# A change to a kernel

A Trainium2 kernel in raw Bass. Each change is traced through the code before it is run; then its result is given, and at the end why.

## The inputs

The reference program's inputs, by name, type and shape:

~~~text
x: float32 [8, 256, 512]
ctx_2048: float32 [8, 256, 512]
g_xattn: float32 [2]
g_ffn: float32 [2]
L0_xattn_w: float32 [512]
L0_xattn_u: float32 [512]
L0_ffn_W1: float32 [2048, 512]
L0_ffn_W2: float32 [512, 2048]
L0_ffn_W3: float32 [2048, 512]
L1_xattn_time_decay: float32 [512]
L1_xattn_time_first: float32 [512]
L1_ffn_gate_w: float32 [8, 512]
L1_ffn_w1: float32 [8, 1024, 512]
L1_ffn_w2: float32 [8, 512, 1024]
L1_ffn_w3: float32 [8, 1024, 512]
~~~

## The kernel

This version passes the check below. Parts that the changes do not touch are left out, as marked.

~~~python
from contextlib import ExitStack
import concourse.bass as bass
from concourse import mybir
F32 = mybir.dt.float32
F16 = mybir.dt.float16
I32 = mybir.dt.int32
ALU = mybir.AluOpType
ACT = mybir.ActivationFunctionType
AX = mybir.AxisListType.X
P = 128
BATCH, T, D = 8, 256, 512
TOK = BATCH * T
NT = 512
NG = TOK // NT
NB = NT // T
C = D // P
W = C * NT
H = 2048
J = H // P
E, I = 8, 1024
IC = I // P
TILES = NT // P
# ... lines 23 to 27 left out
SLOTS = 2 * TOK // P + E - 1
SPARE = (SLOTS - 2 * TOK // P) * P
LIST = E * TOK + SPARE + P
EXPERT = 2 * C * I + IC * D
# ... lines 32 to 38 stand in the diff
    if _g + 1 < NG:
        BRANCHES.append(("pre", _g + 1))
    if _g >= 1:
        BRANCHES.append(("post", _g - 1))
BRANCHES.append(("post", NG - 1))
NORMS = [(k, g, i) for k, g in BRANCHES for i in range(2 if k == "pre" else 1)]
BESIDE = [[("pre", 1, "sums")], [("pre", 1, "norm")], [("pre", 1, "exps"), ("post", -2, "rank")], [("pre", 1, "scan")],
          [("pre", 1, "den")], [("pre", 1, "mix")], [("pre", 1, "sums2")], [("pre", 1, "norm2")],
# ... lines 47 to 54 stand in the diff
    return BRANCHES.index((kind, g))
def norm_index(kind, g, i):
    return NORMS.index((kind, g, i))
# ... lines 58 to 65 stand in the diff
    with ctx:
        def sb(name, shape, dt):
            return ctx.enter_context(nc.sbuf_tensor(name, shape, dt))
        def sem(name):
            return ctx.enter_context(nc.semaphore(name))
        xn_rows = nc.dram_tensor("xn_rows", (TOK + P, D), F32).ap()
        e16 = nc.dram_tensor("e16", (NU * P, 2 * U), F16).ap()
        row_list = nc.dram_tensor("row_list", (LIST, 2), I32).ap()
        weights = sb("weights", [P, 2 * EXPERT], F32)
        w16 = weights[:, :].bitcast(F16)
        n1 = 2 * C * H
        w1s = w16[:, 0:n1].rearrange("p (s c h) -> p s c h", s=2, c=C)
        w3s = w16[:, n1:2 * n1].rearrange("p (s c h) -> p s c h", s=2, c=C)
        w2s = w16[:, 2 * n1:2 * n1 + 2 * J * D].rearrange("p (s j d) -> p s j d", s=2, j=J)
        X = sb("X", [P, 3, C, NT], F32)
        V = sb("V", [P, W], F32)
        K = sb("K", [P, W], F32)
        E1 = sb("E1", [P, W], F32)
        E2 = sb("E2", [P, W], F32)
        SPs = sb("SPs", [P, W], F32)
        SQs = sb("SQs", [P, W], F32)
        xs = sb("xs", [P, 2, 2, C, NT], F16)
# ... lines 88 to 100 left out
        hads = sb("hads", [P, 2, P], F16)
        onesm = sb("onesm", [P, P], F32)
# ... lines 103 to 105 left out
        gw = sb("gw", [P, C, E], F32)
        gsum = sb("gsum", [P, E], F32)
# ... lines 108 to 122 left out
        sl = sb("sl", [P, 4, SLOTS + 1], F32)
        sle = work[:, 0:(SLOTS + 1) * E].rearrange("p (s e) -> p s e", e=E)
        table = sb("table", [P, 4, SLOTS + 1], I32)
        idxt = sb("idxt", [P, 2, 2], I32)
        outl = sb("outl", [P, 2, 2], I32)
        starts = sb("starts", [P, E], I32)
        PS = ctx.enter_context(nc.psum_tensor("PS", [P, 8, NT], F32))
# ... lines 130 to 136 stand in the diff
            lg_done tr_done xt_done raw_done tvar_done tr0_done xn_done x3_out xn_out d_done ex_done
            asg_done rank_done pos_done scat_done cum_done count_done table_done
            idx_in rows_in xT_done xT_used xTl_done up_done act_done slot_down aT_done aT_used aTl_done unit_hi unit_lo
            y_ready gathers g1_done sil_done sig_steps vchain achain gchain""".split()
# ... lines 141 to 147 stand in the diff
        row_s = [sem(f"rows_in{n}") for n in range(2)]
        ysto = [sem(f"y_store{n}") for n in range(2)]
        out_s = [sem(f"out_in{n}") for n in range(2)]
        entry_w = entry[:, :, :, :].bitcast(F32)
        outl_w = outl[:, :, :].bitcast(F32)
        xg = lambda g: X[:, g % 3, :, :].rearrange("p c n -> p (c n)")
        ch = lambda t, c: t[:, c * NT:(c + 1) * NT]
        seq = lambda t: t[:, :].rearrange("p (a t) -> p a t", t=T)
        later = lambda t: seq(t)[:, :, 1:T]
        before = lambda t: seq(t)[:, :, 0:T - 1]
        wide = lambda t: t.rearrange("p (o n) -> p o n", o=1).to_broadcast([P, C, NT])
        cn = lambda t: t.rearrange("p (c n) -> p c n", c=C)
        M_, MSQ, VAR, RS = (E1[:, n * NT:(n + 1) * NT] for n in range(4))
        wstage = work[:, :]
        qstage = [X[:, 1 + n, :, :].rearrange("p c n -> p (c n)") for n in range(2)]
        qtmp = xs[:, 1, :, :, :].rearrange("p a c n -> p (a c n)").bitcast(F32)
        NW, NQ = 2 * C, 4
        def w_dst(u, half):
            return (w1s, w3s)[u // C][:, half, u % C, :]
# ... lines 167 to 169 left out
        CONSTS = [(hads[:, :, :], had), (idn[:, :], ident), (tris[:, :], tri), (ones1[:, :], ones16),
                  (entry[:, :, :, :], tok_id), (ebs[:, :], ebase), (dsc[:, :], desc), (blk[:, :], blocks),
                  (sno[:, :], slot_no), (gw[:, :, :], gate_t)]
        posts_before = lambda b: sum(kind == "post" for kind, _ in BRANCHES[:b])
# ... lines 174 to 181 left out
        def _(sp):
            sp.dma_start(vec[:, :, :], vecs).then_inc(s["hot_in"], 16)
            sp.dma_start(gn[:, :], gains).then_inc(s["hot_in"], 16)
            sp.dma_start(onesm[:, :], ones_mean).then_inc(s["hot_in"], 16)
            sp.dma_start(xg(0), x_cm[0, :, :]).then_inc(x_in[0], 16)
            sp.dma_start(V[:, :], ctx_cm[0, :, :]).then_inc(s["v_in"], 16)
            def load_w(u):
                if u >= 1:
                    sp.wait_ge(s["w_lo"], u)
                sp.dma_start(wstage, (w1t, w3t)[u // C][:, u % C, :]).then_inc(s["w_in"], 16)
            def load_q(u):
                if u >= 2:
                    sp.wait_ge(s["q_lo"], u - 1)
                sp.dma_start(qstage[u % 2], w2t[:, 4 * u:4 * u + 4, :].rearrange("p j d -> p (j d)")).then_inc(q_in[u % 2], 16)
# ... lines 196 to 198 left out
            for t, a in CONSTS:
                sp.dma_start(t, a).then_inc(s["const_in"], 16)
            for item in [x for x in PROLOGUE if isinstance(x, tuple)]:
                if item[0] == "w" and item[1] + 1 < NW:
                    load_w(item[1] + 1)
                if item[0] == "q" and item[1] + 2 < NQ:
                    load_q(item[1] + 2)
            sp.dma_start(row_list.rearrange("(p n) o -> p (n o)", p=P), spare_rows).then_inc(s["spare_in"], 16)
            sp.dma_start(xn_rows[TOK:TOK + P, :], zero_rows).then_inc(s["spare_in"], 16)
            sp.dma_start(out[TOK:TOK + P, :], zero_rows).then_inc(s["spare_in"], 16)
            def load_unit(u, par):
                sp.dma_start(raw[:, par, :], ew[bass.ds(u * P, P), :]).then_inc(unit_in[par], 16)
            def store_unit(u, par):
                sp.wait_ge(s["unit_lo"], u + 1)
                sp.dma_start(e16[bass.ds(u * P, P), :], halves[:, par, :, :].rearrange("p s n -> p (s n)")).then_inc(unit_out[par], 16)
            sp.wait_ge(s["w_lo"], NW)
            load_unit(0, 0)
            load_unit(1, 1)
            with sp.Fori(0, NU // 2 - 1, 1) as m:
                for par in range(2):
                    store_unit(2 * m + par, par)
                    load_unit(2 * m + 2 + par, par)
            for par in range(2):
                store_unit(NU - 2 + par, par)
# ... lines 223 to 239 stand in the diff
            def link(ins):
                chain[0] += 1
                ins.then_inc(s["gchain"], 1)
                gp.wait_ge(s["gchain"], chain[0])
            def butterflies(u):
                a = qstage[u % 2]
                gp.wait_ge(q_in[u % 2], 16 * (u // 2 + 1))
                b4 = qtmp.rearrange("p (b a d) -> p b a d", b=2, a=2)
                a4 = a.rearrange("p (b a d) -> p b a d", b=2, a=2)
                link(gp.tensor_tensor(b4[:, :, 0, :], a4[:, :, 0, :], a4[:, :, 1, :], ADD))
                link(gp.tensor_tensor(b4[:, :, 1, :], a4[:, :, 0, :], a4[:, :, 1, :], SUB))
                link(gp.tensor_tensor(a[:, 0:2 * D], qtmp[:, 0:2 * D], qtmp[:, 2 * D:4 * D], ADD))
                gp.tensor_tensor(a[:, 2 * D:4 * D], qtmp[:, 0:2 * D], qtmp[:, 2 * D:4 * D], SUB).then_inc(s["q_bf"], 1)
                gp.wait_ge(s["q_bf"], u + 1)
            def xsum(kind, g, second):
                b, n = branch_index(kind, g), norm_index(kind, g, int(second))
                if b + second:
# ... lines 257 to 270 stand in the diff
                gp.wait_ge(s["e2_done"], b + 1)
                gp.tensor_tensor(K[:, :], E1[:, :], V[:, :], MUL).then_inc(s["ev1_done"], 1)
                gp.wait_ge(s["q_done"], b + 1)
                gp.wait_ge(s["ev1_done"], b + 1)
                gp.tensor_tensor(E1[:, :], E2[:, :], V[:, :], MUL).then_inc(s["ev2_done"], 1)
            def scatter(g):
                gp.wait_ge(s["spare_in"], 48)
                gp.wait_ge(s["pos_done"], g + 1)
                gp.wait_ge(s["const_in"], 16 * len(CONSTS))
                for i in range(g * TILES, (g + 1) * TILES):
                    for k in range(2):
                        gp.indirect_dma_start(row_list, bass.IndirectOffsetOnAxis(ap=pos[:, k, i:i + 1], axis=0),
                                              entry[:, k, i, :], None).then_inc(s["scat_done"], 16)
# ... lines 284 to 300 stand in the diff
                        run(*step)
            for step in EPILOGUE:
                run(*step)
            gp.wait_ge(s["table_done"], 1)
            gp.wait_ge(s["scat_done"], 16 * 2 * TOK // P)
            gp.wait_ge(s["xn_out"], 16 * NG)
            gp.wait_ge(s["wkv_done"], len(BRANCHES))
            def first_row(i):
                return gp.value_load(table[0:1, 2, bass.ds(i, 1)], min_val=0, max_val=LIST - P)
            def load_list(i, n, par):
                gp.dma_start(idxt[:, par, :], row_list[bass.ds(first_row(i), P), :]).then_inc(idx_s[par], 16)
            def load_out_list(i, par):
                gp.dma_start(outl[:, par, :], row_list[bass.ds(first_row(i), P), :]).then_inc(out_s[par], 16)
            def gather(i, n, par):
                gp.wait_ge(idx_s[par], 16 * n)
                gp.sem_inc(s["gathers"], 1)
                gp.indirect_dma_start(grow[par], None, xn_rows, bass.IndirectOffsetOnAxis(ap=idxt[:, par, 0:1], axis=0)).then_inc(row_s[par], 16)
            def add_out(i, n, par, last=False):
                if not (isinstance(i, int) and i == 0):
# ... lines 320 to 325 left out
                gp.indirect_dma_start(out, bass.IndirectOffsetOnAxis(ap=outl[:, par, 0:1], axis=0), yt[par], None, compute_op=ADD).then_inc(ysto[par], 16)
            gp.wait_ge(s["x3_out"], 16 * NG)
# ... lines 328 to 351 left out
        def _(act):
            chain = [0]
            def link(ins):
                chain[0] += 1
                ins.then_inc(s["achain"], 1)
                act.wait_ge(s["achain"], chain[0])
# ... lines 358 to 368 left out
            def unit_high(u):
                act.wait_ge(unit_in[u % 2], 16 * (u // 2 + 1))
                if u >= 2:
                    act.wait_ge(unit_out[u % 2], 16 * (u // 2))
                act.activation(halves[:, u % 2, 0, :], raw[:, u % 2, :], ACT.Copy, scale=SW).then_inc(s["unit_hi"], 1)
            def w_high(u):
                act.wait_ge(s["w_in"], 16 * (u + 1))
                act.activation(w_dst(u, 0), wstage, ACT.Copy, scale=SW).then_inc(s["w_hi"], 1)
            def q_high(u):
                act.wait_ge(s["q_bf"], u + 1)
                act.activation(q_dst(u, 0), qstage[u % 2], ACT.Copy, scale=SW).then_inc(s["q_hi"], 1)
            def had_high(jj):
                act.wait_ge(s["had_out"], jj + 1)
                for a in range(4):
                    ins = act.activation(w2s[:, 0, 4 * a + jj, :], bank(OUT0 + a), ACT.Copy, scale=float(H) ** -0.5)
                ins.then_inc(s["had_hi"], 1)
            def run(kind, g, step):
                b = branch_index(kind, g)
                layer = 0 if kind == "pre" else 1
                second = step.endswith("2")
                if step in ("sums", "sums2", "norm", "norm2"):
                    n = norm_index(kind, g, int(second))
                if step in ("sums", "sums2"):
                    if second:
                        act.wait_ge(s["wkv_done"], b + 1)
                    else:
                        if b >= 1:
                            act.wait_ge(s["wkv_done"], b)
                        if kind == "pre":
                            act.wait_ge(x_in[g % 3], 16 * (g // 3 + 1))
                        else:
                            act.wait_ge(s["resid_done"], g + 1)
                    act.activation(SPs[:, :], xg(g), ACT.Square).then_inc(s["sq_done"], 1)
                    if second:
                        load_v(b + 1)
                elif step in ("norm", "norm2"):
                    if posts_before(b):
                        act.wait_ge(s["x3_out"], 16 * posts_before(b))
                    act.wait_ge(s["stat_done"], n + 1)
                    act.activation(M_, bank(S0), ACT.Copy)
                    act.activation(MSQ, bank(S0), ACT.Square).then_inc(s["msq_done"], 1)
                    act.wait_ge(s["var_done"], n + 1)
                    link(act.activation(RS, VAR, ACT.Ln, bias=eps[:, 0:1]))
                    act.activation(RS, RS, ACT.Exp, scale=-0.5).then_inc(s["r0_done"], 1)
                elif step == "low":
                    act.wait_ge(s["k_done"], norm_index(kind, g, 1) + 1)
                    if g >= 2:
                        act.wait_ge(s["b_done"], J * (g - 1))
                    act.activation(xs[:, g % 2, 0, :, :].rearrange("p c n -> p (c n)"), K[:, :], ACT.Copy).then_inc(s["xh_done"], 1)
                elif step == "exps":
                    n = norm_index(kind, g, 0)
                    act.wait_ge(s["k_done"], n + 1)
# ... lines 421 to 426 left out
                elif step == "den":
                    act.wait_ge(s["den_done"], b + 1)
                    act.wait_ge(s["ev2_done"], b + 1)
                    link(act.activation(later(E2), later(K), ACT.Ln))
                    act.activation(later(E2), later(E2), ACT.Exp, scale=-1.0).then_inc(s["rec_done"], 1)
                elif step == "rows":
                    load_v(b + 1)
                    for i in range(TILES):
                        act.wait_ge(s["tr_done"], TILES * g + i + 1)
                        act.activation(E1[:, i * D:(i + 1) * D], bank(S0 + i % 2), ACT.Copy).then_inc(s["xt_done"], 1)
                    if g + 3 < NG:
                        act.dma_start(xg(g + 3), x_cm[g + 3, :, :]).then_inc(x_in[g % 3], 16)
                    act.wait_ge(s["xt_done"], TILES * (g + 1))
                    act.dma_start(out[g * NT:(g + 1) * NT, :].rearrange("(i p) d -> p i d", p=P), cn(E1[:, :])).then_inc(s["x3_out"], 16)
                elif step == "gate":
# ... lines 442 to 448 left out
                    act.dma_start(xn_rows[g * NT:(g + 1) * NT, :].rearrange("(i p) d -> p i d", p=P), cn(K[:, :])).then_inc(s["xn_out"], 16)
            def chunk(g, j):
                n = J * g + j
                units = slot_units(g, j)
                unit_high(units[0])
# ... lines 454 to 456 left out
                link(act.activation(sg[:, j % 2, :], bank(ABANK), ACT.Exp, scale=-1.0 / (SW * SX)))
                link(act.activation(sg[:, j % 2, :], sg[:, j % 2, :], ACT.Ln, bias=one[:, 0:1]))
                act.activation(sg[:, j % 2, :], sg[:, j % 2, :], ACT.Exp, scale=-1.0).then_inc(s["sig_done"], 1)
                unit_high(units[1])
                if n >= 2:
# ... lines 462 to 478 stand in the diff
                    for step in steps_beside(g, j):
                        run(*step)
            for step in EPILOGUE:
                run(*step)
            h1 = PS[:, 0:2, :].rearrange("p b n -> p (b n)")
            def block(i, par):
# ... lines 485 to 494 left out
                if not (isinstance(i, int) and i == 0):
                    act.wait_ge(s["slot_down"], i)
                act.activation(aTt[par][:, 0, :, :], aTp, ACT.Copy).then_inc(s["aT_used"], 1)
            act.wait_ge(s["xn_out"], 16 * NG)
# ... lines 499 to 505 left out
        def _(ve):
            chain = [0]
            def link(ins):
                chain[0] += 1
                ins.then_inc(s["vchain"], 1)
                ve.wait_ge(s["vchain"], chain[0])
# ... lines 512 to 515 left out
            for lay in range(2):
                link(ve.tensor_scalar(nm[:, lay, :], vec[:, 1 + 2 * lay, :], 0.0, -1.0, MAXO, MUL))
                link(ve.tensor_tensor(um[:, lay, :], vec[:, 1 + 2 * lay, :], nm[:, lay, :], ADD))
# ... lines 519 to 523 left out
            def newton(r, tmp, var, scale):
                link(ve.tensor_tensor(tmp, r, r, MUL))
                link(ve.scalar_tensor_tensor(tmp, var, EPS, tmp, ADD, MUL))
                link(ve.tensor_scalar(tmp, tmp, -0.5 * scale, 1.5 * scale, MUL, ADD))
                link(ve.tensor_tensor(tmp, tmp, r, MUL))
            def run(kind, g, step):
                b = branch_index(kind, g)
                layer = 0 if kind == "pre" else 1
# ... lines 532 to 558 stand in the diff
                            c = a // NB
                            t = slice(a * T, (a + 1) * T)
                            ins = ve.tensor_tensor_scan(dst[:, t], dec[:, layer, c:c + 1].to_broadcast([P, T]), src[:, t], 0.0, MUL, ADD)
                        last(ins)
# ... lines 563 to 580 stand in the diff
                    ve.scalar_tensor_tensor(xg(g), E1[:, :], sc[:, layer:layer + 1], xg(g), MUL, ADD).then_inc(s["wkv_done"], 1)
                    ve.wait_ge(s["wkv_done"], b + 1)
                elif step == "rows":
                    ve.wait_ge(s["lg_done"], g + 1)
                    ve.tensor_copy(q[0][:, :, :], bank(S1)[:, 0:TILES * E].rearrange("p (i e) -> p i e", e=E)).then_inc(s["raw_done"], 1)
                    for i in range(TILES):
                        ve.wait_ge(s["xt_done"], TILES * g + i + 1)
                        link(ve.bn_stats(st[:, i, :], E1[:, i * D:(i + 1) * D]))
# ... lines 589 to 591 left out
                elif step == "gate":
                    ve.wait_ge(s["tr0_done"], g + 1)
                    newton(rt[:, 0, :], rt[:, 1, :], mv[:, :, 1], 1.0)
                    for i in range(TILES):
                        ins = ve.tensor_scalar(K[:, i * D:(i + 1) * D], E1[:, i * D:(i + 1) * D], mv[:, i, 0:1], rt[:, 1, i:i + 1], SUB, MUL)
                    ins.then_inc(s["xn_done"], 1)
                    wide_e = lambda t: t.rearrange("p (i o) -> p i o", o=1).to_broadcast([P, TILES, E])
                    wide_i = lambda t: t.rearrange("p (o e) -> p o e", o=1).to_broadcast([P, TILES, E])
# ... lines 600 to 610 left out
                    ve.wait_ge(s["const_in"], 16 * len(CONSTS))
# ... lines 612 to 621 left out
                    ve.tensor_tensor(f, oh1, oh2, ADD).then_inc(s["d_done"], 1)
# ... lines 623 to 628 left out
                    for k, (d, keep) in enumerate(((d1, keep1), (d2, keep2))):
                        tt(d, d, keep, MUL)
                        link(ve.tensor_reduce(sm, d, AX, ADD))
                        link(ve.reciprocal(sm, sm))
                        link(ve.tensor_scalar(entry_w[:, k, g * TILES:(g + 1) * TILES, 1], sm, sc[:, 3:4], None, MUL))
                elif step == "rank":
                    ve.wait_ge(s["rank_done"], g + 1)
                    rk = bank(S0)[:, 0:TILES * E].rearrange("p (i e) -> p i e", e=E)
                    wide_i = lambda t: t.rearrange("p (o e) -> p o e", o=1).to_broadcast([P, TILES, E])
                    _, oh1, oh2, _, _, _, _, _, f, tmp = (t[:, :, :] for t in q)
                    link(ve.tensor_tensor(f, rk, wide_i(ebs[:, :]), ADD))
                    for k, oh in enumerate((oh1, oh2)):
                        link(ve.tensor_tensor(tmp, oh, f, MUL))
                        link(ve.tensor_reduce(r4[3][:, :], tmp, AX, ADD))
                        ins = ve.tensor_copy(pos[:, k, g * TILES:(g + 1) * TILES], r4[3][:, :])
                        if k == 0:
# ... lines 645 to 650 stand in the diff
            def chunk(g, j):
                n = J * g + j
                units = slot_units(g, j)
                unit_low(units[0])
                ve.wait_ge(s["sig_done"], n + 1)
                ve.tensor_tensor(sg[:, j % 2, :], bank(ABANK), sg[:, j % 2, :], MUL).then_inc(s["s_done"], 1)
                ve.wait_ge(s["b_done"], n + 1)
                ve.wait_ge(s["s_done"], n + 1)
                ve.scalar_tensor_tensor(sg[:, j % 2, :], sg[:, j % 2, :], SH / (SW * SX) ** 2, bank(BBANK), MUL, MUL).then_inc(s["hid_done"], 1)
# ... lines 660 to 666 stand in the diff
                    ins = ve.scalar_tensor_tensor(X[:, g % 3, c, :], bank(OUT0 + c), sc[:, 2:3], X[:, g % 3, c, :], MUL, ADD)
# ... lines 668 to 692 stand in the diff
                for j in range(J):
                    chunk(g, j)
                    for step in steps_beside(g, j):
                        run(*step)
            resid(NG - 1)
            for step in EPILOGUE:
                run(*step)
            ve.tensor_copy(a16[:, 0, 0, :], cum[:, :]).then_inc(s["cum_done"], 1)
            ve.wait_ge(s["count_done"], 1)
            link(ve.tensor_copy(cnt[:, 0, :], bank(S1)[:, 0:E]))
            wide16 = cnt[:, 0, :].rearrange("p (e o) -> p e o", o=1).to_broadcast([P, E, 16])
            link(ve.tensor_tensor(cmp16[:, :, :], wide16, blk[:, :].rearrange("p (o j) -> p o j", o=1).to_broadcast([P, E, 16]), ALU.is_gt))
            link(ve.tensor_reduce(cnt[:, 1, :], cmp16[:, :, :], AX, ADD))
            link(ve.memset(cnt[:, 3, :], 1.0))
            link(ve.tensor_tensor_scan(cnt[:, 2, :], cnt[:, 3, :], cnt[:, 1, :], 0.0, MUL, ADD))
            link(ve.tensor_scalar(cnt[:, 4, :], cnt[:, 2, :], 1.0, None, ADD))
            link(ve.tensor_copy(starts[:, :], cnt[:, 4, :]))
            sno3 = sno[:, :].rearrange("p (s o) -> p s o", o=1).to_broadcast([P, SLOTS + 1, E])
            cum3 = cnt[:, 2, :].rearrange("p (o e) -> p o e", o=1).to_broadcast([P, SLOTS + 1, E])
            link(ve.tensor_tensor(sle[:, :, :], sno3, cum3, ALU.is_ge))
            link(ve.tensor_reduce(sl[:, 0, :], sle[:, :, :], AX, ADD))
            link(ve.tensor_tensor(sle[:, :, :], sle[:, :, :], cum3, MUL))
            link(ve.tensor_reduce(sl[:, 1, :], sle[:, :, :], AX, MAXO))
            link(ve.tensor_tensor(sl[:, 2, :], sno[:, :], sl[:, 1, :], SUB))
            link(ve.tensor_scalar(sl[:, 2, :], sl[:, 2, :], float(P), None, MUL))
            link(ve.scalar_tensor_tensor(sl[:, 2, :], sl[:, 0, :], float(TOK), sl[:, 2, :], MUL, ADD))
# ... lines 719 to 725 stand in the diff
                link(ve.scalar_tensor_tensor(sl[:, 1, :], sl[:, 0, :], float(e), sl[:, 1, :], ALU.is_equal, ADD))
            link(ve.tensor_scalar(sl[:, 1, :], sl[:, 1, :], float(2 * EXPERT), None, MUL))
            ve.tensor_copy(table[:, 1, :], sl[:, 1, :]).then_inc(s["table_done"], 1)
            h1 = PS[:, 0:2, :].rearrange("p b n -> p (b n)")
            h3 = PS[:, 2:4, :].rearrange("p b n -> p (b n)")
            def hidden(i):
# ... lines 732 to 734 left out
                if not (isinstance(i, int) and i == 0):
                    ve.wait_ge(s["aT_done"], i)
                ve.scalar_tensor_tensor(sil[1], sil[0], SH / (SW * SX) ** 2, h3, MUL, MUL).then_inc(s["act_done"], 1)
            def rows_low(i, par):
                ve.wait_ge(s["xT_used"], i + 1)
                ve.scalar_tensor_tensor(xTt[par][:, 1, :, :], xTp, SX, xTt[par][:, 0, :, :], MUL, SUB).then_inc(s["xTl_done"], 1)
            def hidden_low(i, par):
                ve.wait_ge(s["aT_used"], i + 1)
                ve.tensor_tensor(aTt[par][:, 1, :, :], aTp, aTt[par][:, 0, :, :], SUB).then_inc(s["aTl_done"], 1)
            def evac_y(i, n, par):
                ve.wait_ge(s["slot_down"], i + 2)
                ve.wait_ge(out_s[par], 16 * n)
                ve.tensor_scalar(yt[par], bank(7), outl_w[:, par, 1:2], None, MUL).then_inc(s["y_ready"], 1)
# ... lines 748 to 758 left out
            with ve.Fori(1, (SLOTS - 1) // 2, 1) as m:
# ... lines 760 to 769 left out
        def _(te):
            PAIRS = ((0, 0), (0, 1), (1, 0))
            def run(kind, g, step):
                b = branch_index(kind, g)
                second = step.endswith("2")
# ... lines 775 to 781 stand in the diff
                    te.matmul(bank(S0), onesm[:, :], E2[:, 2 * NT:3 * NT], start=True, stop=True)
                    te.matmul(bank(S1), onesm[:, :], E2[:, 3 * NT:4 * NT], start=True, stop=True).then_inc(s["stat_done"], 1)
                elif step == "rows":
                    te.wait_ge(s["wkv_done"], b + 1)
                    te.wait_ge(s["gw_ready"], 1)
                    xv = X[:, g % 3, :, :]
                    for i in range(TILES):
                        for c in range(C):
                            ins = te.matmul(bank(S1)[:, i * E:(i + 1) * E], xv[:, c, i * P:(i + 1) * P], gw[:, c, :], start=(c == 0), stop=(c == C - 1))
                    ins.then_inc(s["lg_done"], 1)
                    for i in range(TILES):
                        if i == 1:
                            te.wait_ge(s["raw_done"], g + 1)
                        if i >= 2:
                            te.wait_ge(s["xt_done"], TILES * g + i - 1)
                        for c in range(C):
                            ins = te.transpose(bank(S0 + i % 2)[:, c * P:(c + 1) * P], xv[:, c, i * P:(i + 1) * P], idn[:, :])
                        ins.then_inc(s["tr_done"], 1)
                elif step == "rank":
                    te.wait_ge(s["asg_done"], g + 1)
                    te.wait_ge(s["var_done"], norms_taken[0])
                    te.wait_ge(s["xt_done"], TILES * (g + 1))
                    for i in range(TILES):
                        o = bank(S0)[:, i * E:(i + 1) * E]
                        te.matmul(o, tris[:, :], a16[:, 0, i, :], start=True, stop=False)
                        ins = te.matmul(o, ones1[:, :], a16[:, 1, i, :], start=False, stop=True)
                    ins.then_inc(s["rank_done"], 1)
            norms_taken = [0]
            def up(g, j):
                for bk, w, sem_, free in ((ABANK, w1s, "a_done", "s_done"), (BBANK, w3s, "b_done", "hid_done")):
                    if not (isinstance(j, int) and J * g + j == 0):
                        te.wait_ge(s[free], J * g + j)
                    for n, (a, b) in enumerate(PAIRS):
                        for c in range(C):
                            ins = te.matmul(bank(bk), w[:, a, c, bass.ds(j * P, P)], xs[:, g % 2, b, c, :],
                                            start=(n == 0 and c == 0), stop=(n == 2 and c == C - 1))
                    ins.then_inc(s[sem_], 1)
            def down(g, j, par):
                te.wait_ge(s["hl_done"], J * g + j + 1)
                first, last = isinstance(j, int) and j == 0, isinstance(j, int) and j == J - 1
                if first and g >= 1:
                    te.wait_ge(s["resid_done"], g)
                for c in range(C):
                    for n, (a, b) in enumerate(PAIRS):
                        ins = te.matmul(bank(OUT0 + c), w2s[:, a, j, c * P:(c + 1) * P], hs[:, par, b, :],
                                        start=first and n == 0, stop=last and n == 2)
# ... lines 828 to 848 stand in the diff
            for g in range(NG):
                te.wait_ge(s["xs_ready"], g + 1)
                up(g, 0)
                for j in range(1, J):
                    up(g, j)
                    down(g, j - 1, (j - 1) % 2)
                    for step in steps_beside(g, j - 1):
                        run(*step)
                down(g, J - 1, (J - 1) % 2)
                for step in steps_beside(g, J - 1):
                    run(*step)
            for step in EPILOGUE:
                run(*step)
            te.wait_ge(s["cum_done"], 1)
            te.matmul(bank(S1)[:, 0:E], ones1[:, :], a16[:, 0, 0, :], start=True, stop=True).then_inc(s["count_done"], 1)
            te.wait_ge(s["table_done"], 1)
            load = lambda row, i, top: te.value_load(table[0:1, row, bass.ds(i, 1)], min_val=0, max_val=top)
            def rows_t(i, n, par):
                te.wait_ge(row_s[par], 16 * n)
                if not (isinstance(i, int) and i == 0):
                    te.wait_ge(s["xTl_done"], i)
                for c in range(C):
                    ins = te.transpose(bank(4)[:, c * P:(c + 1) * P], grow[par][:, c * P:(c + 1) * P], idn[:, :])
                    if isinstance(i, int) and i == 0 and c == 0:
                        ins.then_inc(s["slot_down"], 1)
                ins.then_inc(s["xT_done"], 1)
            ROWS_FIRST = ((0, 0), (0, 1), (1, 0))
# ... lines 876 to 883 stand in the diff
                    for k, (b, a) in enumerate(ROWS_FIRST):
                        for n in range(2 * I // NT):
                            ins = te.matmul(bank(n), xTt[par][:, b, c, :], weights_of(off, 2 * I // NT * c + n, a),
                                            start=(c == 0 and k == 0), stop=(c == C - 1 and k == 2))
                ins.then_inc(s["up_done"], 1)
            def experts_down(i, par):
                off = load(1, i, 2 * EXPERT)
                te.wait_ge(s["aTl_done"], i + 1)
                te.wait_ge(s["y_ready"], i + 1)
                for c in range(IC):
                    for k, (b, a) in enumerate(ROWS_FIRST):
                        ins = te.matmul(bank(7), aTt[par][:, b, c, :], weights_of(off, 2 * C * I // U + c, a),
                                        start=(c == 0 and k == 0), stop=(c == IC - 1 and k == 2))
                ins.then_inc(s["slot_down"], 1)
            def hidden_t(i):
                te.wait_ge(s["act_done"], i + 2)
                if not (isinstance(i, int) and i == 0):
# ... lines 901 to 916 left out
def kernel(**inputs):
# ... lines 918 to 931 left out
    wide = lambda v, dt: np.broadcast_to(np.asarray(v, dt), (P, len(v)))
# ... lines 933 to 967 left out
~~~

## The check

Each version is built for the chip and then run in the instruction-level simulator with its race detector on. The run must end, and the outputs must be finite and agree with the reference within bounds. A version can fail by a data race, a semaphore race, a deadlock, NaN or inf, wrong values, a read of memory that it has not written, or a refusal by the build. The simulator fills memory that was never written with NaN and refuses most reads of bytes that still belong to an earlier tile.

## Change 1, to the kernel above

~~~diff
--- before.py
+++ after.py
@@ -32,7 +32,8 @@
 U = NT
 EU = EXPERT // U
 NU = E * EU
-SLOT_UNITS = NU // (NG * J)
+CHUNK_UNITS = [4, 3, 2, 3, 3, 2, 4, 3, 4, 3, 2, 3, 3, 2, 4, 3]
+assert NG * sum(CHUNK_UNITS) == NU
 ADD, SUB, MUL, MAXO = ALU.add, ALU.subtract, ALU.mult, ALU.max
 BRANCHES = [("pre", 0)]
 for _g in range(NG):
@@ -47,8 +48,9 @@
           [("pre", 1, "low"), ("post", -1, "sums")], [("post", -1, "norm")], [("post", -1, "exps")],
           [("post", -1, "scan")], [("post", -1, "den")], [("post", -1, "mix")], [("post", -1, "rows")],
           [("post", -1, "gate")]]
-PROLOGUE = ["sums", ("w", 0), "norm", ("q", 0), ("w", 1), "exps", ("q", 1), ("w", 2), "scan", ("w", 3), ("q", 2), "den",
-            ("w", 4), "mix", ("q", 3), ("w", 5), "sums2", ("w", 6), "norm2", ("w", 7), "low"]
+PROLOGUE = ["sums", ("q", 0), "norm", ("q", 1), ("w", 0), "router", ("q", 2), "exps", "scan", ("w", 1), ("w", 2), ("q", 3),
+            "den", ("w", 3), "mix", ("w", 4), ("w", 5), ("h", 0), "next groups", "sums2", ("h", 1), ("w", 6), "norm2",
+            ("h", 2), ("w", 7), "low", ("h", 3)]
 EPILOGUE = [("post", NG - 1, s) for s in ("sums", "norm", "exps")] + [("post", NG - 2, "rank")] + \
            [("post", NG - 1, s) for s in ("scan", "den", "mix", "rows", "gate", "rank")]
 def branch_index(kind, g):
@@ -58,8 +60,8 @@
 def steps_beside(g, j):
     return [(kind, g + d, step) for kind, d, step in BESIDE[j] if 0 <= g + d < NG]
 def slot_units(g, j):
-    n = SLOT_UNITS * (J * g + j)
-    return range(n, n + SLOT_UNITS)
+    n = g * sum(CHUNK_UNITS) + sum(CHUNK_UNITS[:j])
+    return range(n, n + CHUNK_UNITS[j])
 def build(nc, x_cm, ctx_cm, vecs, gains, w1t, w3t, w2t, gate_t, ew, had, ones_mean, ident,
           tri, ones16, tok_id, ebase, desc, blocks, slot_no, spare_rows, zero_rows, out):
     ctx = ExitStack()
@@ -130,7 +132,7 @@
         bank = lambda n: PS[:, n, :]
         ABANK, BBANK, OUT0, S0, S1 = 0, 1, 2, 6, 7
         names = """const_in hot_in gains_th scal_ready decay_a dec_ready gsum_ready gmean_ready gw_ready zeroed
-            w_in w_hi w_lo q_bf q_hi q_lo xsum_done had_out had_hi had_lo spare_in
+            w_in w_hi w_lo q_bf q_hi q_lo kc_done p_done num_done had_out had_hi had_lo spare_in
             v_in v_used sq_done sums_done stat_done msq_done var_done r0_done k_done xh_done xs_ready
             e1_done e2_done ev1_done ev2_done q_done den_done rec_done wkv_done
             a_done b_done sig_done s_done hid_done hh_done hl_done down_done out_done resid_done
@@ -141,7 +143,7 @@
         s = {n: sem(n) for n in names}
         x_in = [sem(f"x_in{n}") for n in range(3)]
         q_in = [sem(f"q_in{n}") for n in range(2)]
-        wl = sem("expert_in")
+        wl = [sem(f"expert_in{n}") for n in range(2)]
         unit_in = [sem(f"unit_in{n}") for n in range(2)]
         unit_out = [sem(f"unit_out{n}") for n in range(2)]
         idx_s = [sem(f"idx_in{n}") for n in range(2)]
@@ -223,17 +225,27 @@
             for par in range(2):
                 sp.wait_ge(unit_out[par], 16 * (NU // 2))
             sp.wait_ge(s["down_done"], NG * J)
-            wreg = w16.rearrange("p (b c n) -> p b c n", b=2, c=EU)
-            e16v = e16.rearrange("(e c p) n -> e p c n", e=E, c=EU)
+            pieces = EU // 2
+            wreg = w16.rearrange("p (b c n) -> p b c n", b=2, c=pieces)
+            e16v = e16.rearrange("(e c u p) n -> e c p u n", e=E, c=pieces, u=2)
+            def load_piece(e, c, par):
+                sp.dma_start(wreg[:, e % 2, bass.ds(c, 1), :].rearrange("p o (u n) -> p (o u) n", u=2),
+                             e16v[e, bass.ds(c, 1), :, :, :].rearrange("o p u n -> p (o u) n")).then_inc(wl[par], 16)
             for e in range(E):
-                if e >= 1:
-                    sp.wait_ge(wl, 16 * e)
                 if e == 2:
                     sp.wait_ge(s["table_done"], 1)
                 if e >= 2:
                     first = sp.value_load(starts[0:1, e - 2:e - 1], min_val=1, max_val=SLOTS + 1)
                     sp.wait_ge(s["slot_down"], first)
-                sp.dma_start(wreg[:, e % 2, :, :], e16v[e, :, :, :]).then_inc(wl, 16)
+                before = 16 * (pieces // 2) * e
+                for par in range(2):
+                    if e >= 1:
+                        sp.wait_ge(wl[par], before)
+                    load_piece(e, par, par)
+                with sp.Fori(1, pieces // 2, 1) as m:
+                    for par in range(2):
+                        sp.wait_ge(wl[par], before + 16 * m)
+                        load_piece(e, 2 * m + par, par)
         @blockv.gpsimd
         def _(gp):
             chain = [0]
@@ -257,14 +269,32 @@
                     gp.wait_ge(s["wkv_done"], b + second)
                 if n >= 1:
                     gp.wait_ge(s["stat_done"], n)
-                    gp.wait_ge(s["xsum_done"], n)
+                    gp.wait_ge(s["sums_done"], n)
                 if kind == "pre" and not second:
                     gp.wait_ge(x_in[g % 3], 16 * (g // 3 + 1))
                 if kind == "post":
                     gp.wait_ge(s["resid_done"], g + 1)
                 xv = xg(g)
                 link(gp.tensor_tensor(E2[:, 0:2 * NT], xv[:, 0:2 * NT], xv[:, 2 * NT:4 * NT], ADD))
-                gp.tensor_tensor(E2[:, 2 * NT:3 * NT], E2[:, 0:NT], E2[:, NT:2 * NT], ADD).then_inc(s["xsum_done"], 1)
+                link(gp.tensor_tensor(E2[:, 2 * NT:3 * NT], E2[:, 0:NT], E2[:, NT:2 * NT], ADD))
+                gp.wait_ge(s["sq_done"], n + 1)
+                link(gp.tensor_tensor(SPs[:, 0:2 * NT], SPs[:, 0:2 * NT], SPs[:, 2 * NT:4 * NT], ADD))
+                gp.tensor_tensor(E2[:, 3 * NT:4 * NT], SPs[:, 0:NT], SPs[:, NT:2 * NT], ADD).then_inc(s["sums_done"], 1)
+            def centre(kind, g, second):
+                b, n = branch_index(kind, g), norm_index(kind, g, int(second))
+                gp.wait_ge(s["msq_done"], n + 1)
+                if posts_before(b):
+                    gp.wait_ge(s["xn_out"], 16 * posts_before(b))
+                gp.tensor_tensor(cn(K[:, :]), cn(xg(g)), wide(M_), SUB).then_inc(s["kc_done"], 1)
+            def numerator(b):
+                gp.wait_ge(s["p_done"], b + 1)
+                gp.wait_ge(s["ev2_done"], b + 1)
+                gp.tensor_tensor(later(E1), later(E1), before(SPs), ADD).then_inc(s["num_done"], 1)
+            def low(g):
+                gp.wait_ge(s["xh_done"], g + 1)
+                gp.wait_ge(s["k_done"], norm_index("pre", g, 1) + 1)
+                f = lambda half: xs[:, g % 2, half, :, :].rearrange("p c n -> p (c n)")
+                gp.tensor_tensor(f(1), K[:, :], f(0), SUB).then_inc(s["xs_ready"], 1)
             def products(b):
                 gp.wait_ge(s["v_in"], 16 * (b + 1))
                 gp.wait_ge(s["e1_done"], b + 1)
@@ -284,17 +314,21 @@
             def run(kind, g, step):
                 if step in ("sums", "sums2"):
                     xsum(kind, g, step == "sums2")
+                if step in ("norm", "norm2"):
+                    centre(kind, g, step == "norm2")
+                if step == "low":
+                    low(g)
                 if step == "exps":
                     products(branch_index(kind, g))
+                if step == "scan":
+                    numerator(branch_index(kind, g))
                 if step == "rank":
                     scatter(g)
-            run("pre", 0, "sums")
-            butterflies(0)
-            butterflies(1)
-            run("pre", 0, "exps")
-            butterflies(2)
-            butterflies(3)
-            run("pre", 0, "sums2")
+            for item in PROLOGUE:
+                if isinstance(item, str):
+                    run("pre", 0, item)
+                elif item[0] == "q":
+                    butterflies(item[1])
             for g in range(NG):
                 for j in range(J):
                     for step in steps_beside(g, j):
@@ -462,17 +496,17 @@
                     act.wait_ge(s["down_done"], n - 1)
                 act.wait_ge(s["hid_done"], n + 1)
                 act.activation(hs[:, j % 2, 0, :], sg[:, j % 2, :], ACT.Copy).then_inc(s["hh_done"], 1)
-                unit_high(units[2])
+                for u in units[2:]:
+                    unit_high(u)
             for item in PROLOGUE:
-                if isinstance(item, str):
+                if item == "next groups":
+                    act.wait_ge(s["q_lo"], NQ)
+                    for g in (1, 2):
+                        act.dma_start(xg(g), x_cm[g, :, :]).then_inc(x_in[g], 16)
+                elif isinstance(item, str):
                     run("pre", 0, item)
                 else:
-                    (w_high if item[0] == "w" else q_high)(item[1])
-            act.wait_ge(s["q_lo"], NQ)
-            for g in (1, 2):
-                act.dma_start(xg(g), x_cm[g, :, :]).then_inc(x_in[g], 16)
-            for jj in range(4):
-                had_high(jj)
+                    {"w": w_high, "q": q_high, "h": had_high}[item[0]](item[1])
             for g in range(NG):
                 for j in range(J):
                     chunk(g, j)
@@ -532,27 +566,14 @@
                 second = step.endswith("2")
                 if step in ("sums", "sums2", "norm", "norm2"):
                     n = norm_index(kind, g, int(second))
-                if step in ("sums", "sums2"):
-                    ve.wait_ge(s["sq_done"], n + 1)
-                    link(ve.tensor_tensor(SPs[:, 0:2 * NT], SPs[:, 0:2 * NT], SPs[:, 2 * NT:4 * NT], ADD))
-                    ve.tensor_tensor(E2[:, 3 * NT:4 * NT], SPs[:, 0:NT], SPs[:, NT:2 * NT], ADD).then_inc(s["sums_done"], 1)
-                elif step in ("norm", "norm2"):
+                if step in ("norm", "norm2"):
                     ve.wait_ge(s["msq_done"], n + 1)
                     ve.tensor_tensor(VAR, bank(S1), MSQ, SUB).then_inc(s["var_done"], 1)
-                    if posts_before(b):
-                        ve.wait_ge(s["xn_out"], 16 * posts_before(b))
-                    link(ve.tensor_tensor(cn(K[:, :]), cn(xg(g)), wide(M_), SUB))
-                    if kind == "pre" and not second:
-                        ve.wait_ge(x_in[g % 3], 16 * (g // 3 + 1))
                     ve.wait_ge(s["r0_done"], n + 1)
                     ve.wait_ge(s["var_done"], n + 1)
                     newton(RS, MSQ, VAR, SX if second else 1.0)
+                    ve.wait_ge(s["kc_done"], n + 1)
                     ve.tensor_tensor(cn(K[:, :]), cn(K[:, :]), wide(MSQ), MUL).then_inc(s["k_done"], 1)
-                elif step == "low":
-                    ve.wait_ge(s["xh_done"], g + 1)
-                    ve.wait_ge(s["k_done"], norm_index(kind, g, 1) + 1)
-                    f = lambda half: xs[:, g % 2, half, :, :].rearrange("p c n -> p (c n)")
-                    ve.tensor_tensor(f(1), K[:, :], f(0), SUB).then_inc(s["xs_ready"], 1)
                 elif step == "scan":
                     def scan(dst, src, last):
                         for a in range(C * NB):
@@ -563,18 +584,18 @@
                     ve.wait_ge(s["e1_done"], b + 1)
                     scan(SQs, E1, lambda ins: ins.then_inc(s["q_done"], 1))
                     ve.wait_ge(s["ev1_done"], b + 1)
-                    scan(SPs, K, link)
+                    scan(SPs, K, lambda ins: ins.then_inc(s["p_done"], 1))
                 elif step == "den":
                     ve.wait_ge(s["e2_done"], b + 1)
                     ve.wait_ge(s["q_done"], b + 1)
+                    ve.wait_ge(s["p_done"], b + 1)
                     ve.tensor_tensor(later(K), later(E2), before(SQs), ADD).then_inc(s["den_done"], 1)
-                    ve.wait_ge(s["ev2_done"], b + 1)
-                    link(ve.tensor_tensor(later(E1), later(E1), before(SPs), ADD))
                 elif step == "mix":
                     ve.wait_ge(s["rec_done"], b + 1)
                     ve.wait_ge(s["den_done"], b + 1)
                     link(ve.tensor_tensor(later(K), later(K), later(E2), MUL))
                     link(ve.scalar_tensor_tensor(later(K), later(K), -2.0, later(E2), ADD, MUL))
+                    ve.wait_ge(s["num_done"], b + 1)
                     link(ve.tensor_tensor(later(E1), later(E1), later(K), MUL))
                     ve.tensor_scalar(seq(E1)[:, :, 0:1], seq(V)[:, :, 0:1], -1.0, None, MUL).then_inc(s["v_used"], 1)
                     ve.wait_ge(s["v_used"], b + 1)
@@ -645,6 +666,18 @@
                             link(ins)
                     ins.then_inc(s["pos_done"], 1)
                     ve.wait_ge(s["pos_done"], g + 1)
+            def router():
+                ve.wait_ge(s["const_in"], 16 * len(CONSTS))
+                ve.tensor_reduce(gsum[:, :], gw[:, :, :].rearrange("p c e -> p e c"), AX, ADD).then_inc(s["gsum_ready"], 1)
+                ve.wait_ge(s["gmean_ready"], 1)
+                ve.wait_ge(s["gsum_ready"], 1)
+                link(ve.tensor_copy(gsum[:, :], bank(S0)[:, 0:E]))
+                ve.tensor_tensor(gw[:, :, :], gw[:, :, :], gsum[:, :].rearrange("p (o e) -> p o e", o=1).to_broadcast([P, C, E]), SUB).then_inc(s["gw_ready"], 1)
+            def had_low(jj):
+                ve.wait_ge(s["had_hi"], jj + 1)
+                for a in range(4):
+                    ins = ve.scalar_tensor_tensor(w2s[:, 1, 4 * a + jj, :], bank(OUT0 + a), float(H) ** -0.5, w2s[:, 0, 4 * a + jj, :], MUL, SUB)
+                ins.then_inc(s["had_lo"], 1)
             def unit_low(u):
                 ve.wait_ge(s["unit_hi"], u + 1)
                 ve.scalar_tensor_tensor(halves[:, u % 2, 1, :], raw[:, u % 2, :], SW, halves[:, u % 2, 0, :], MUL, SUB).then_inc(s["unit_lo"], 1)
@@ -660,7 +693,8 @@
                 unit_low(units[1])
                 ve.wait_ge(s["hh_done"], n + 1)
                 ve.tensor_tensor(hs[:, j % 2, 1, :], sg[:, j % 2, :], hs[:, j % 2, 0, :], SUB).then_inc(s["hl_done"], 1)
-                unit_low(units[2])
+                for u in units[2:]:
+                    unit_low(u)
             def resid(g):
                 ve.wait_ge(s["down_done"], J * (g + 1))
                 for c in range(C):
@@ -668,25 +702,18 @@
                 ins.then_inc(s["resid_done"], 1)
                 ve.wait_ge(s["resid_done"], g + 1)
             for item in PROLOGUE:
-                if isinstance(item, str):
+                if item == "router":
+                    router()
+                elif isinstance(item, str):
                     run("pre", 0, item)
+                elif item[0] == "h":
+                    had_low(item[1])
                 elif item[0] == "w":
                     ve.wait_ge(s["w_hi"], item[1] + 1)
                     ve.scalar_tensor_tensor(w_dst(item[1], 1), wstage, SW, w_dst(item[1], 0), MUL, SUB).then_inc(s["w_lo"], 1)
                 else:
                     ve.wait_ge(s["q_hi"], item[1] + 1)
                     ve.scalar_tensor_tensor(q_dst(item[1], 1), qstage[item[1] % 2], SW, q_dst(item[1], 0), MUL, SUB).then_inc(s["q_lo"], 1)
-            ve.wait_ge(s["const_in"], 16 * len(CONSTS))
-            ve.tensor_reduce(gsum[:, :], gw[:, :, :].rearrange("p c e -> p e c"), AX, ADD).then_inc(s["gsum_ready"], 1)
-            ve.wait_ge(s["gmean_ready"], 1)
-            ve.wait_ge(s["gsum_ready"], 1)
-            link(ve.tensor_copy(gsum[:, :], bank(S0)[:, 0:E]))
-            ve.tensor_tensor(gw[:, :, :], gw[:, :, :], gsum[:, :].rearrange("p (o e) -> p o e", o=1).to_broadcast([P, C, E]), SUB).then_inc(s["gw_ready"], 1)
-            for jj in range(4):
-                ve.wait_ge(s["had_hi"], jj + 1)
-                for a in range(4):
-                    ins = ve.scalar_tensor_tensor(w2s[:, 1, 4 * a + jj, :], bank(OUT0 + a), float(H) ** -0.5, w2s[:, 0, 4 * a + jj, :], MUL, SUB)
-                ins.then_inc(s["had_lo"], 1)
             for g in range(NG):
                 if g >= 1:
                     resid(g - 1)
@@ -719,7 +746,7 @@
             link(ve.tensor_copy(table[:, 2, :], sl[:, 2, :]))
             link(ve.tensor_scalar(sl[:, 0, :], sl[:, 0, :], float(E - 1), None, ALU.min))
             link(ve.tensor_copy(table[:, 0, :], sl[:, 0, :]))
-            link(ve.tensor_scalar(sl[:, 3, :], sl[:, 0, :], 1.0, 16.0, ADD, MUL))
+            link(ve.tensor_scalar(sl[:, 3, :], sl[:, 0, :], 1.0, 16.0 * (EU // 4), ADD, MUL))
             link(ve.tensor_copy(table[:, 3, :], sl[:, 3, :]))
             link(ve.tensor_scalar(sl[:, 1, :], sl[:, 0, :], 1.0, None, ALU.is_equal))
             for e in range(3, E, 2):
@@ -775,7 +802,6 @@
                 if step in ("sums", "sums2"):
                     n = norm_index(kind, g, int(second))
                     te.wait_ge(s["sums_done"], n + 1)
-                    te.wait_ge(s["xsum_done"], n + 1)
                     if n >= 1:
                         te.wait_ge(s["var_done"], n)
                     norms_taken[0] = n + 1
@@ -828,21 +854,27 @@
                 ins.then_inc(s["down_done"], 1)
                 return ins
             te.wait_ge(s["hot_in"], 48)
-            run("pre", 0, "sums")
-            run("pre", 0, "sums2")
-            te.wait_ge(s["gsum_ready"], 1)
-            te.wait_ge(s["var_done"], 2)
-            te.matmul(bank(S0)[:, 0:E], onesm[:, :], gsum[:, :], start=True, stop=True).then_inc(s["gmean_ready"], 1)
-            te.wait_ge(s["const_in"], 16 * len(CONSTS))
-            te.wait_ge(s["q_lo"], NQ)
-            for jj in range(4):
-                if jj >= 1:
-                    te.wait_ge(s["had_lo"], jj)
-                for a in range(4):
-                    for n, (k, half) in enumerate((k, half) for k in range(4) for half in range(2)):
-                        sign = bin(a & k).count("1") % 2
-                        ins = te.matmul(bank(OUT0 + a), hads[:, sign, :], w2s[:, half, 4 * k + jj, :], start=(n == 0), stop=(n == 7))
-                ins.then_inc(s["had_out"], 1)
+            for item in PROLOGUE:
+                if item == "router":
+                    te.wait_ge(s["gsum_ready"], 1)
+                    te.wait_ge(s["var_done"], 1)
+                    te.matmul(bank(S0)[:, 0:E], onesm[:, :], gsum[:, :], start=True, stop=True).then_inc(s["gmean_ready"], 1)
+                elif isinstance(item, str):
+                    if item == "sums2":
+                        te.wait_ge(s["gw_ready"], 1)
+                    run("pre", 0, item)
+                elif item[0] == "h":
+                    jj = item[1]
+                    if jj == 0:
+                        te.wait_ge(s["const_in"], 16 * len(CONSTS))
+                        te.wait_ge(s["q_lo"], NQ)
+                    else:
+                        te.wait_ge(s["had_lo"], jj)
+                    for a in range(4):
+                        for n, (k, half) in enumerate((k, half) for k in range(4) for half in range(2)):
+                            sign = bin(a & k).count("1") % 2
+                            ins = te.matmul(bank(OUT0 + a), hads[:, sign, :], w2s[:, half, 4 * k + jj, :], start=(n == 0), stop=(n == 7))
+                    ins.then_inc(s["had_out"], 1)
             te.wait_ge(s["had_lo"], 4)
             te.wait_ge(s["w_lo"], NW)
             te.wait_ge(s["gw_ready"], 1)
@@ -876,8 +908,9 @@
             def weights_of(off, unit, half):
                 return w16[:, bass.ds(off + (2 * unit + half) * U, U)]
             def experts_up(i, par):
-                loads, off = load(3, i, 16 * E), load(1, i, 2 * EXPERT)
-                te.wait_ge(wl, loads)
+                loads, off = load(3, i, 16 * (EU // 4) * E), load(1, i, 2 * EXPERT)
+                te.wait_ge(wl[0], loads)
+                te.wait_ge(wl[1], loads)
                 te.wait_ge(s["xTl_done"], i + 1)
                 te.wait_ge(s["act_done"], i + 1)
                 for c in range(C):
~~~

### Trace

1. Hunks in order.
 - Constants: `CHUNK_UNITS` replaces three units per chunk; `slot_units` uses it.
 - `PROLOGUE` is reordered and gains "router", ("h", jj), "next groups".
 - Semaphores: `xsum_done` goes; `kc_done`, `p_done`, `num_done` come; `wl` becomes two.
 - SP: expert loads into `wreg` in 12 pieces through `Fori`.
 - GpSimd: takes the square sums (SPs, E2), centring (K, E1), numerator (E1, SPs), low half (xs), and walks PROLOGUE.
 - ACT: `units[2:]`, prologue dispatch with X loads and `had_high`.
 - VE: loses those operations, gains `router`, `had_low`.
 - Table row 3 is scaled by EU // 4.
 - TE: drops the `xsum_done` wait, walks PROLOGUE (banks S0, S1, 2..5), waits on both `wl`.

2. Units. The list sums to 24 + 24 = 48; 4 * 48 = 192 = NU, so the assert holds. g=0: j=0 gives 0..3, j=1 gives 4..6, j=2 gives 7,8; g=3, j=15 gives 189..191. The smallest chunk has two, so `units[1]` exists. Can a chunk of four stall? `unit_high(3)` needs load 3, which SP issues after `store_unit(1)`, waiting `unit_lo` 2. VE does unit 1 before `units[2:]`, with no need of unit 3. `halves` is guarded by `unit_out` at 16 * (u // 2), `raw` by the store's `unit_lo` wait. No cycle.

3. Expert pieces. EU=24, pieces=12, so wreg has n = 49152/24 = 2048 fp16 = two units of 1024. Source rows (e c u p) = 8*12*2*128 = 24576 = NU*P. Its o step is 2*P*1024, twice the u step, so (o u) merges; so does the destination (2048 against 1024). `weights_of` finds unit k at 1024k, where piece k//2 puts it.

4. Loop: pieces 0,1, then m=1..5 gives 2,3 up to 10,11. Waits for e=0 are 16,...,80 on each parity; e=1 starts with `wait_ge(wl[par], 96)`. So one DMA per semaphore is in flight, which meets the skill's DMA page warning about two transfers sharing a semaphore. Table row 3 is (e+1)*96, at most 768, and the load's top is 16*6*8 = 768. TE waits for both parities. Does `before = 16 * ...` break the `before` lambda? It is local to SP's function; GpSimd's `numerator` sees the outer one. Reuse of the half still follows `slot_down` >= first, and the first overwrite follows `down_done` 64.

5. GpSimd sums. SPs is written by ACT Square, and GpSimd waits `sq_done` n+1. Could the next Square overwrite SPs being read? ACT's norm waits `stat_done` n+1, which TE raises after `sums_done` n+1. E2's fourth quarter: `wait_ge(s["stat_done"], n)` covers TE's read, `wkv_done` covers the mix readers. Each dependent pair is linked, and all operands are in SBUF, as GpSimd requires.

6. Centring. GpSimd writes K after `msq_done` n+1; M_ precedes MSQ on ACT. Old K readers: in mix, closed by `wkv_done` in xsum; ACT's low, closed by `xh_done`, which `low` on GpSimd waits; GpSimd's own low, closed by the `link` waits of the next xsum; the xn DMA, closed by `xn_out`. VE multiplies K after `kc_done`. ACT's exps overwrites M_ only after `k_done`, hence after centring. VE lost its `x_in` and `sq_done` waits; its in-place write of xg follows `kc_done`, and GpSimd had waited `x_in` and `sq_done` before. newton writes MSQ, not M_, so it may overlap centring.

7. Numerator. It waits `p_done` and `ev2_done` b+1, then reads SPs and writes later(E1). VE's mix waits `num_done` before touching E1, and `v_used` comes after it, so V is also free of GpSimd. den waits `p_done` before overwriting K, which the scan reads. In a pre branch the next SPs writer, Square of sums2, waits `wkv_done` b+1, after `num_done`.

8. Low half. xs half 1 follows `xh_done` g+1, and ACT had waited `b_done` J*(g-1), so TE has left that buffer. For g=1 the bytes were qtmp, used by GpSimd itself and finished through `q_bf`.

9. The moved `sums_done`: VE's increment also implied that VE had finished earlier PSUM reads. Does TE's next sums race them in S0 or S1? After rank at j=2, VE reads S0. With a pre branch the next TE sums is sums2 at j=6; GpSimd waits `wkv_done`, raised by VE after rank. In the last group the next is post sums at j=8; GpSimd's earlier `scatter` waits `pos_done`. After rows, ACT reads S0/S1 for tiles 2 and 3; the next `sq_done` comes from ACT afterwards, and GpSimd waits for it. VE's S1 raw copy is held by `raw_done` on TE. The bank reads stay ordered.

10. Router. TE waits `gsum_ready` 1 and `var_done` 1; the latter follows `msq_done`, so ACT and VE have read S0 and S1. VE copies S0 after `gmean_ready`, then raises `gw_ready`; TE's sums2 waits it before writing S0. gw is loaded by then: `const_in` 160.

11. Hadamard. TE h0 waits `q_lo` 4 and constants, writes banks 2..5; ACT waits `had_out` jj+1, VE `had_hi` jj+1, TE h1 waits `had_lo` 1. No two engines share a bank unordered. "next groups" waits `q_lo` 4 before loading X[1], X[2], the staging buffers.

12. Is there a cycle in the prologue?
 - q2 needs SP's load_q(2), issued at `q_lo` 1; load_q(3) needs `q_lo` 2; load_w(1) needs `w_lo` 1. All precede on VE.
 - GpSimd's q3 follows numerator, needing VE's scan, placed before q3 on VE; scan needs exps on ACT and GpSimd, both earlier.
 - ACT h0 needs TE h0, needing VE q3: placed earlier everywhere.
 - TE sums2 needs GpSimd sums2, needing VE mix and ACT Square, after ACT h0, whose `had_out` is already issued by TE. h1..h3 repeat this.
 - Strings "router" and "next groups" match no printed branch in the other engines' `run`; on VE "low" matches none and "sums" only the one that sets n.

13. Left-out lines: `load_v`, ACT's exps body, `q_dst`, and the aliases of raw and halves are unseen. Unit loads still start at `w_lo` 8. Semaphores grow by three. The riskiest access is TE's rewrite of S0 after VE's rank read, closed by `wkv_done` or `pos_done` on GpSimd. No fault stands in the printed lines, so the forecast is a pass.

Verdict before the run: it passes the check (chance of passing: 84 in 100).

### Result

The version passed the check.

## Why change 1 passed

A near version deadlocked:

~~~text
DeadlockException: Deadlock detected!
simulate(): machine quiescent with 56 timeline(s) still parked — deadlock:
  core 0 I-1311: parked on SemWait { wait: SyncWait { sync_type: semaphore, id: 113, ant_name: Some("q_bf"), wait_mode: sem_ge_imm, wait_value: Some(3), wait_reg: None }, receive_overhead_ns: 8 }
  core 0 I-2994: parked on SemWait { wait: SyncWait { sync_type: semaphore, id: 114, ant_name: Some("q_hi"), wait_mode: sem_ge_imm, wait_value: Some(3), wait_reg: None }, receive_overhead_ns: 7 }
[cut]
~~~

From that version to this one:

~~~diff
--- before.py
+++ after.py
@@ -49,5 +49,5 @@
           [("post", -1, "scan")], [("post", -1, "den")], [("post", -1, "mix")], [("post", -1, "rows")],
           [("post", -1, "gate")]]
-PROLOGUE = ["sums", ("q", 0), "norm", ("q", 1), ("w", 0), "router", "exps", ("q", 2), ("w", 1), "scan", ("w", 2), ("q", 3),
+PROLOGUE = ["sums", ("q", 0), "norm", ("q", 1), ("w", 0), "router", ("q", 2), "exps", "scan", ("w", 1), ("w", 2), ("q", 3),
             "den", ("w", 3), "mix", ("w", 4), ("w", 5), ("h", 0), "next groups", "sums2", ("h", 1), ("w", 6), "norm2",
             ("h", 2), ("w", 7), "low", ("h", 3)]
~~~

The easiest place to break is the spot of `("q", 2)` in `PROLOGUE`, which now orders GpSimd as well. GpSimd's `products`, run at "exps", holds `gp.wait_ge(s["q_done"], b + 1)`, and VE raises `q_done` only inside "scan". The rule comes from the code: each engine walks its stream in order, so no item that VE must finish before "scan" may need GpSimd work placed after "exps".

This version has `("q", 2), "exps", "scan"`. GpSimd finishes `butterflies(2)` first, VE passes `q_hi` 3 and reaches "scan", and `q_done` 1 releases `products`.

The near version had `"exps", ("q", 2), ("w", 1), "scan"`. The message shows a wait for `q_bf` 3, likely ACT's `q_high(2)`, and one for `q_hi` 3, the wait VE has before `q_lo`. `q_bf` 3 needs `butterflies(2)`, behind `products`, which waits for `q_done` 1, behind VE's wait. GpSimd's own parked wait is inferred, since the message is cut.

The earlier kernel ran `butterflies(2)` after "exps" on GpSimd too, but its `PROLOGUE` put "scan" before `("q", 2)` on VE, which protected it. `("q", 3)` still follows "scan" here.

On a chip. No chip run of this version is shown, and a pass in the simulator leaves that open.

The trace in hindsight. The forecast was right. Step 12 decided it, by walking the prologue for a cycle. It gave q2 only its load (`q_lo` 1) and said "scan needs exps on ACT and GpSimd, both earlier". It never set down that `products` itself waits for `q_done` from VE's scan, so the tightest edge, q2 before exps, was not closed. Recounted: 48 units per group and 192 in all, 96 per expert and parity, 768 at most, `const_in` 160, `down_done` 64. Step 13 leaned on left-out lines for `load_v` and ACT's exps; the pass settles those doubts for the simulator only.

To carry over. When one shared list sets the order on several in-order engines, check for each item every wait inside its body, and see that the engine that meets the wait is not held first by an item the waiter runs later.
